# Reworking the global activation-max broadcast at the loop's end, and moving the weight-threshold step within VectorE's tick 0

A Trainium2 kernel in raw Bass, reviewed for correctness before it was run.

## The reference

~~~python
import numpy as np
import jax
import jax.numpy as jnp
def _softmax(x, axis=-1):
    return jax.nn.softmax(x, axis=axis)
def _gelu(x):
    return jax.nn.gelu(x, approximate=True)
def _silu(x):
    return jax.nn.silu(x)
def _sigmoid(x):
    return jax.nn.sigmoid(x)
def _layernorm(x, axis=-1, eps=1e-05):
    m = jnp.mean(x, axis=axis, keepdims=True)
    v = jnp.var(x, axis=axis, keepdims=True)
    return (x - m) / jnp.sqrt(v + eps)
def _scatter_add(tgt, idx, src, axis=0):
    return tgt.at[idx].add(src)
def _segment_sum(src, seg, n):
    return jax.ops.segment_sum(src, seg, n)
kernel_name = 'mk_xattn_ffn_d1_seqx_r4_cf60b7'
def setup_inputs(seed: int=0):
    np.random.seed(seed)
    _w = jnp.asarray
    def _rec_inputs():
        import jax
        import jax.numpy as jnp
        _rk = jax.random.key(seed)
        x = 7.22e-05 + 1 * jax.random.normal(jax.random.fold_in(_rk, 1), (16, 112, 256), jnp.float32)
        _lenS = 112 - jax.random.randint(jax.random.fold_in(_rk, 7), (16,), 0, max(1, 112 // 4) + 1, jnp.int32)
        _lenS2 = 375 - jax.random.randint(jax.random.fold_in(_rk, 8), (16,), 0, max(1, 375 // 4) + 1, jnp.int32)
        _ctx_1024P = jax.random.normal(jax.random.fold_in(_rk, 11), (16, 16, 256), jnp.float32)
        _ctx_1024c = jax.random.dirichlet(jax.random.fold_in(_rk, 511), 0.3 * jnp.ones((16,), jnp.float32), (16, 375))
        _ctx_1024t = jnp.einsum('bsk,bkd->bsd', _ctx_1024c, _ctx_1024P)
        _ctx_1024t = _ctx_1024t * jax.lax.rsqrt(jnp.mean(jnp.square(_ctx_1024t)) + 1e-12) * 0.953939
        ctx_1024 = 4.13588e-05 + 0.999923 * (_ctx_1024t + 0.3 * jax.random.normal(jax.random.fold_in(_rk, 611), (16, 375, 256), jnp.float32))
        return (x, ctx_1024)
    x, ctx_1024 = _rec_inputs()
    def _L0_xattn_setup():
        import jax, jax.numpy as jnp
        import numpy as np
        B, SQ, SK, D = (4, 512, 512, 256)
        key = jax.random.key(seed)
        ks = jax.random.split(key, 8)
        s = 1.0 / np.sqrt(D)
        return {'input_seq': jax.random.normal(ks[0], (B, SQ, D), jnp.float32), 'condition_seq': jax.random.normal(ks[1], (B, SK, D), jnp.float32), 'Wq': jax.random.normal(ks[2], (D, D), jnp.float32) * s, 'bq': jnp.zeros((D,), jnp.float32), 'Wk': jax.random.normal(ks[3], (D, D), jnp.float32) * s, 'bk': jnp.zeros((D,), jnp.float32), 'Wv': jax.random.normal(ks[4], (D, D), jnp.float32) * s, 'bv': jnp.zeros((D,), jnp.float32)}
    _L0_xattn_all = _L0_xattn_setup()
    _L0_xattn_in = {k: v for k, v in _L0_xattn_all.items() if k in ('Wq', 'bq', 'Wk', 'bk', 'Wv', 'bv')}
    del _L0_xattn_all
    def _L0_ffn_setup():
        import jax, jax.numpy as jnp
        import numpy as np
        EPS = 1e-05
        THRESHOLD = 0.7
        QMAX = 127.0
        def _fake_quant_act(x):
            scale = jnp.maximum(jnp.max(jnp.abs(x)), 1e-08) / QMAX
            q = jnp.round(jnp.clip(x / scale, -QMAX, QMAX)) * scale
            return x + jax.lax.stop_gradient(q - x)
        def _ternary_quant_weight(w):
            absw = jnp.abs(w)
            delta = THRESHOLD * jnp.mean(absw)
            mask = (absw > delta).astype(w.dtype)
            alpha = jnp.sum(absw * mask) / jnp.maximum(jnp.sum(mask), 1.0)
            wq = alpha * jnp.sign(w) * mask
            return w + jax.lax.stop_gradient(wq - w)
        key = jax.random.key(seed)
        k1, k2 = jax.random.split(key)
        B, S, D_IN, D_OUT = (4, 2048, 256, 256)
        x = jax.random.normal(k1, (B, S, D_IN), dtype=jnp.float32)
        weight = jax.random.normal(k2, (D_OUT, D_IN), dtype=jnp.float32) * np.sqrt(2.0 / D_IN)
        gamma = jnp.ones((D_IN,), dtype=jnp.float32)
        beta = jnp.zeros((D_IN,), dtype=jnp.float32)
        return {'x': x, 'weight': weight, 'gamma': gamma, 'beta': beta}
    _L0_ffn_all = _L0_ffn_setup()
    _L0_ffn_in = {k: v for k, v in _L0_ffn_all.items() if k in ('weight', 'gamma', 'beta')}
    del _L0_ffn_all
    return {'x': x, 'ctx_1024': ctx_1024, 'L0_xattn_Wq': _L0_xattn_in['Wq'], 'L0_xattn_bq': _L0_xattn_in['bq'], 'L0_xattn_Wk': _L0_xattn_in['Wk'], 'L0_xattn_bk': _L0_xattn_in['bk'], 'L0_xattn_Wv': _L0_xattn_in['Wv'], 'L0_xattn_bv': _L0_xattn_in['bv'], 'L0_ffn_weight': _L0_ffn_in['weight'], 'L0_ffn_gamma': _L0_ffn_in['gamma'], 'L0_ffn_beta': _L0_ffn_in['beta']}
def reference(x, ctx_1024, L0_xattn_Wq, L0_xattn_bq, L0_xattn_Wk, L0_xattn_bk, L0_xattn_Wv, L0_xattn_bv, L0_ffn_weight, L0_ffn_gamma, L0_ffn_beta):
    import jax
    import jax.numpy as jnp
    def _L0_xattn_ref(input_seq, condition_seq, Wq, bq, Wk, bk, Wv, bv):
        import jax, jax.numpy as jnp
        import numpy as np
        B, SQ, SK, D = (4, 512, 512, 256)
        q = jnp.einsum('bsd,ed->bse', input_seq, Wq) + bq
        k = jnp.einsum('btd,ed->bte', condition_seq, Wk) + bk
        v = jnp.einsum('btd,ed->bte', condition_seq, Wv) + bv
        scores = jnp.einsum('bse,bte->bst', q, k)
        attn = jax.nn.softmax(scores, axis=-1)
        attended = jnp.einsum('bst,bte->bse', attn, v)
        return attended
    def _L0_ffn_ref(x, weight, gamma, beta):
        import jax, jax.numpy as jnp
        import numpy as np
        EPS = 1e-05
        THRESHOLD = 0.7
        QMAX = 127.0
        def _fake_quant_act(x):
            scale = jnp.maximum(jnp.max(jnp.abs(x)), 1e-08) / QMAX
            q = jnp.round(jnp.clip(x / scale, -QMAX, QMAX)) * scale
            return x + jax.lax.stop_gradient(q - x)
        def _ternary_quant_weight(w):
            absw = jnp.abs(w)
            delta = THRESHOLD * jnp.mean(absw)
            mask = (absw > delta).astype(w.dtype)
            alpha = jnp.sum(absw * mask) / jnp.maximum(jnp.sum(mask), 1.0)
            wq = alpha * jnp.sign(w) * mask
            return w + jax.lax.stop_gradient(wq - w)
        mu = jnp.mean(x, axis=-1, keepdims=True)
        var = jnp.mean(jnp.square(x - mu), axis=-1, keepdims=True)
        xn = (x - mu) * jax.lax.rsqrt(var + EPS) * gamma + beta
        xq = _fake_quant_act(xn)
        wq = _ternary_quant_weight(weight)
        return jnp.einsum('bsi,oi->bso', xq, wq)
    x = x + _L0_xattn_ref(_layernorm(x, axis=-1), ctx_1024, L0_xattn_Wq, L0_xattn_bq, L0_xattn_Wk, L0_xattn_bk, L0_xattn_Wv, L0_xattn_bv)
    x = x + _L0_ffn_ref(_layernorm(x, axis=-1), L0_ffn_weight, L0_ffn_gamma, L0_ffn_beta)
    return x
_drawn_inputs = setup_inputs
def setup_inputs(seed=0):
    import zlib
    import numpy as np
    out = dict(_drawn_inputs(seed))
    spreads = {'L0_xattn_bq': (0.0, 0.1),
     'L0_xattn_bk': (0.0, 0.1),
     'L0_xattn_bv': (0.0, 0.1),
     'L0_ffn_gamma': (1.0, 0.2),
     'L0_ffn_beta': (0.0, 0.1)}
    factors = {}
    for name, (base, spread) in spreads.items():
        noise = np.random.default_rng([zlib.crc32(name.encode()), seed]).standard_normal(out[name].shape)
        drawn = base * np.exp(spread * noise) if base else spread * noise
        out[name] = jnp.asarray(drawn.astype(out[name].dtype))
    for name, factor in factors.items():
        out[name] = (out[name] * factor).astype(out[name].dtype)
    return out
~~~

## The kernel before

This version passed the check below.

~~~python
from contextlib import ExitStack
import concourse.bass as bass
from concourse import mybir
F32 = mybir.dt.float32
F32R = mybir.dt.float32r
BF16 = mybir.dt.bfloat16
F16 = mybir.dt.float16
ALU = mybir.AluOpType
ACT = mybir.ActivationFunctionType
AX = mybir.AxisListType
P = 128
EPS = 1e-5
QMAX = 127.0
THRESHOLD = 0.7
OFFSET = 1536.0
ROUND = 1.5 * 2.0 ** 23 + 0x6600
def cross_attention_then_ternary_ffn(nc, x, ctx, ctx_t, wqk, wvf, bv, out):
    B, SQ, D = x.shape
    SK = ctx.shape[1]
    KD = D // P
    KT = 3
    TP = SK // KT
    assert SK == KT * TP and TP <= P and D == KD * P and SQ <= P
    ROWS = B * SQ
    W2 = KD * D
    PAIRS = B // 2
    ctx_rows = ctx.rearrange("b (p j) d -> b p (j d)", j=KT)
    with ExitStack() as stack:
        def sb(name, shape, dt=F32):
            return stack.enter_context(nc.sbuf_tensor(name, shape, dt))
        def bank(name):
            return stack.enter_context(nc.psum_tensor(name, [P, 512], F32))
        def sem(name):
            return stack.enter_context(nc.semaphore(name))
        wqk_sb = sb("wqk_sb", [P, 2 * W2 + KD])
        wvf_sb = sb("wvf_sb", [P, 2 * W2 + 2 * KD])
        bv_all = sb("bv_all", [SQ, D])
        wq = wqk_sb[:, 0:W2].rearrange("p (k d) -> p k d", k=KD)
        wk = wqk_sb[:, W2:2 * W2].rearrange("p (k d) -> p k d", k=KD)
        bq = wqk_sb[:, 2 * W2:2 * W2 + KD]
        wv_t = wvf_sb[:, 0:W2]
        w_t = wvf_sb[:, W2:2 * W2]
        gamma = wvf_sb[:, 2 * W2:2 * W2 + KD]
        beta = wvf_sb[:, 2 * W2 + KD:2 * W2 + 2 * KD]
        ident = sb("ident", [P, P])
        ones = sb("ones", [P, P])
        minus_half = sb("minus_half", [SQ, 1])
        eps1, eps2 = sb("eps1", [SQ, 1]), sb("eps2", [SQ, 1])
        gamma_n = sb("gamma_n", [P, KD])
        qk_hi, qk_lo = sb("qk_hi", [P, KD, D], F32R), sb("qk_lo", [P, KD, D], F32R)
        wv_hi, wv_lo = sb("wv_hi", [P, KD, D], F32R), sb("wv_lo", [P, KD, D], F32R)
        qk_b = sb("qk_b", [P, KD])
        x_sb = sb("x_sb", [SQ, B, D])
        x1_sb = sb("x1_sb", [SQ, B, D])
        y_t = sb("y_t", [P, KD, ROWS])
        ctx_t_sb = sb("ctx_t_sb", [P, 2, KD * SK])
        SKE = SK + SK % 2
        ctx_t_hi, ctx_t_lo = sb("ctx_t_hi", [P, 2, KD, SKE], F32R), sb("ctx_t_lo", [P, 2, KD, SKE], F32R)
        ctx_sb = sb("ctx_sb", [TP, 2, KT, D])
        xn = sb("xn", [SQ, 2, D])
        xn_t_hi, xn_t_lo = sb("xn_t_hi", [P, KD, 2, SQ], F32R), sb("xn_t_lo", [P, KD, 2, SQ], F32R)
        q_t_hi, q_t_lo = sb("q_t_hi", [P, KD, 2, SQ], F32R), sb("q_t_lo", [P, KD, 2, SQ], F32R)
        probs = sb("probs", [SQ, 2, SK])
        probs_t = sb("probs_t", [TP, 2, KT, SQ])
        o_t_hi, o_t_lo = sb("o_t_hi", [P, KD * SQ], F32R), sb("o_t_lo", [P, KD * SQ], F32R)
        xbv = sb("xbv", [SQ, 2, D])
        z = sb("z", [SQ, 2, D])
        stats1 = sb("stats1", [SQ, 2, 6])
        stats2 = sb("stats2", [SQ, 2, 6])
        mv1 = sb("mv1", [SQ, 2, 2])
        mv2 = sb("mv2", [SQ, 2, 2])
        ve1 = sb("ve1", [SQ, 2])
        ve2 = sb("ve2", [SQ, 2])
        rstd1 = sb("rstd1", [SQ, 2])
        rstd2 = sb("rstd2", [SQ, 2])
        neg_max = sb("neg_max", [SQ, 2])
        row_sum = sb("row_sum", [SQ, 2])
        inv_sum = sb("inv_sum", [SQ, 2])
        w_abs = sb("w_abs", [P, W2])
        w_sign = sb("w_sign", [P, W2])
        w_sum = sb("w_sum", [P, 1])
        w_delta = sb("w_delta", [P, 1])
        w_kept = sb("w_kept", [P, W2])
        w_count_sum = sb("w_count_sum", [P, 2])
        w_max1 = sb("w_max1", [P, 1])
        w_inv = sb("w_inv", [P, 1])
        w_alpha = sb("w_alpha", [P, 1])
        w_q = sb("w_q", [P, KD, D], F16)
        w_q_sum = sb("w_q_sum", [1, 2, D], F16)
        ones_16 = sb("ones_16", [P, 1], F16)
        minus_offset = sb("minus_offset", [1, SQ], F16)
        y_max = sb("y_max", [P, B])
        y_max_p = sb("y_max_p", [P, 1])
        y_max_1 = sb("y_max_1", [1, 1])
        act_scale = sb("act_scale", [P, 1])
        act_inv = sb("act_inv", [P, 1])
        out_scale = sb("out_scale", [P, 1])
        round_c = sb("round_c", [P, 1])
        y_r = sb("y_r", [P, KD, ROWS])
        y_q = y_r[:, :, :].bitcast(F16).rearrange("p k (s h) -> p k s h", h=2)[:, :, :, 0]
        ffn_sb = sb("ffn_sb", [SQ, 2, 2, D])
        out_sb = sb("out_sb", [SQ, B, D])
        ps_scores = [bank("ps_scores0"), bank("ps_scores1")]
        ps_probs_t, ps_o_t, ps_att = bank("ps_probs_t"), bank("ps_o_t"), bank("ps_att")
        ps_xn_t, ps_q_t, ps_z_t = bank("ps_xn_t"), bank("ps_q_t"), bank("ps_z_t")
        ROUND_BY = {"dve": (0, 4), "act": (1, 3, 5), "pool": (2, 6, 7)}
        FINISH_BY = {"dve": (0, 1, 2, 4, 5, 7), "pool": (3, 6)}
        ps_tail = [ps_scores[0], ps_scores[1], ps_probs_t, ps_xn_t, ps_q_t, ps_o_t, ps_att, ps_z_t]
        LOOP_END = 12
        CTX_T_AHEAD = 3
        STORE_ORDER = (0, 1, 2, 4, 3, 5, 7, 6)
        TAIL_EARLY = 5
        wqk_in, wvf_in, bv_in = sem("wqk_in"), sem("wvf_in"), sem("bv_in")
        x_in = [sem("x_in0"), sem("x_in1"), sem("x_in2")]
        X_PARTS = [(0, 2), (2, 6), (6, B)]
        ctx_t_in = [sem("ctx_t_in0"), sem("ctx_t_in1")]
        ctx_in = [sem("ctx_in0"), sem("ctx_in1")]
        ones_ready, ident_zero, ident_ready = sem("ones_ready"), sem("ident_zero"), sem("ident_ready")
        half_ready, consts_ready = sem("half_ready"), sem("consts_ready")
        qk_in_psum, qk_b_in_psum = sem("qk_in_psum"), sem("qk_b_in_psum")
        qk_hi_ready, qk_lo_ready, qk_b_ready = sem("qk_hi_ready"), sem("qk_lo_ready"), sem("qk_b_ready")
        wv_hi_ready, wv_lo_ready = sem("wv_hi_ready"), sem("wv_lo_ready")
        stats1_done, mv1_ready, ve1_ready, rstd1_ready = sem("stats1_done"), sem("mv1_ready"), sem("ve1_ready"), sem("rstd1_ready")
        xn_ready, xn_t_in_psum, xn_t_hi_ready, xn_t_lo_ready = sem("xn_ready"), sem("xn_t_in_psum"), sem("xn_t_hi_ready"), sem("xn_t_lo_ready")
        q_t_in_psum, q_t_hi_ready, q_t_lo_ready = sem("q_t_in_psum"), sem("q_t_hi_ready"), sem("q_t_lo_ready")
        ctx_t_pad_ready, ctx_t_hi_ready, ctx_t_lo_ready = sem("ctx_t_pad_ready"), sem("ctx_t_hi_ready"), sem("ctx_t_lo_ready")
        scores_ready, neg_max_ready, probs_ready = sem("scores_ready"), sem("neg_max_ready"), sem("probs_ready")
        probs_t_in_psum, probs_t_ready = sem("probs_t_in_psum"), sem("probs_t_ready")
        o_t_in_psum, o_t_hi_ready, o_t_lo_ready = sem("o_t_in_psum"), sem("o_t_hi_ready"), sem("o_t_lo_ready")
        att_in_psum, inv_sum_ready, xbv_ready, x1_ready = sem("att_in_psum"), sem("inv_sum_ready"), sem("xbv_ready"), sem("x1_ready")
        stats2_done, mv2_ready, ve2_ready, rstd2_ready = sem("stats2_done"), sem("mv2_ready"), sem("ve2_ready"), sem("rstd2_ready")
        z_ready, z_t_in_psum, y_t_ready, y_max_ready = sem("z_ready"), sem("z_t_in_psum"), sem("y_t_ready"), sem("y_max_ready")
        w_abs_ready, w_sign_ready, w_total_in_psum = sem("w_abs_ready"), sem("w_sign_ready"), sem("w_total_in_psum")
        w_delta_ready, w_kept_ready, w_counts_in_psum = sem("w_delta_ready"), sem("w_kept_ready"), sem("w_counts_in_psum")
        gamma_n_ready = sem("gamma_n_ready")
        w_q_sum_in_psum, w_q_sum_ready = sem("w_q_sum_in_psum"), sem("w_q_sum_ready")
        w_step, w_alpha_ready = sem("w_step"), sem("w_alpha_ready")
        max_step, max_row_in_psum, max_all_in_psum = sem("max_step"), sem("max_row_in_psum"), sem("max_all_in_psum")
        inv_ready, out_scale_ready = sem("inv_ready"), sem("out_scale_ready")
        rounded = {"act": sem("rounded_act"), "dve": sem("rounded_dve"), "pool": sem("rounded_pool")}
        finished = {"dve": sem("finished_dve"), "pool": sem("finished_pool")}
        ffn_in_psum, ffn_scaled, stored = sem("ffn_in_psum"), sem("ffn_scaled"), sem("stored")
        def at_least(eng, semaphore, n):
            if isinstance(n, int) and n <= 0:
                return
            eng.wait_ge(semaphore, n)
        def half(t):
            return t // 2
        def after_pair(semaphores, by, n):
            name = next(e for e, pairs in by.items() if n in pairs)
            return semaphores[name], by[name].index(n) + 1
        def have(b, lo, hi):
            return not isinstance(b, int) or lo <= b <= hi
        def ticks(eng, first, loop_first, loop_last, last, tick):
            for t in range(first, loop_first):
                tick(t, t % 2)
            with eng.Fori(loop_first // 2, loop_last // 2) as pair:
                tick(2 * pair, 0)
                tick(2 * pair + 1, 1)
            for t in range(loop_last, last):
                tick(t, t % 2)
        def xb(b):
            return x_sb[:, b, :] if isinstance(b, int) else x_sb[:, bass.ds(b, 1), :].rearrange("p o d -> p (o d)")
        def x1b(b):
            return x1_sb[:, b, :] if isinstance(b, int) else x1_sb[:, bass.ds(b, 1), :].rearrange("p o d -> p (o d)")
        def landed(b, par):
            return 16 * (b // 2 + 1) if isinstance(b, int) else 8 * (b - par) + 16
        def y_cols(b, k):
            if isinstance(b, int):
                return y_t[:, k, b * SQ:(b + 1) * SQ]
            return y_t[:, k, bass.ds(b * SQ, SQ)]
        block = stack.enter_context(nc.Block())
        @block.sync
        def _(sp):
            def load_x(n):
                lo, hi = X_PARTS[n]
                sp.dma_start(x_sb[:, lo:hi, :], x[lo:hi].rearrange("b s d -> s b d")).then_inc(x_in[n], 16)
            def of_batch(src, b):
                return src[b] if isinstance(b, int) else src[bass.ds(b, 1)].rearrange("o p n -> p (o n)")
            def load_ctx_t(b, par):
                at_least(sp, ctx_t_lo_ready, b - 1)
                sp.dma_start(ctx_t_sb[:, par, :], of_batch(ctx_t, b)).then_inc(ctx_t_in[par], 16)
            def load_ctx(b, par):
                at_least(sp, o_t_in_psum, b - 1)
                sp.dma_start(ctx_sb[:, par, :, :].rearrange("p j d -> p (j d)"), of_batch(ctx_rows, b)).then_inc(ctx_in[par], 16)
            load_x(0)
            sp.dma_start(wqk_sb[:, :], wqk).then_inc(wqk_in, 16)
            load_x(1)
            load_ctx_t(0, 0)
            sp.dma_start(wvf_sb[:, :], wvf).then_inc(wvf_in, 16)
            load_ctx_t(1, 1)
            load_ctx(0, 0)
            load_x(2)
            sp.dma_start(bv_all[:, :], bv.partition_broadcast(SQ)).then_inc(bv_in, 16)
            load_ctx(1, 1)
            load_ctx_t(2, 0)
            load_ctx_t(3, 1)
            load_ctx_t(4, 0)
            with sp.Fori(1, (B - CTX_T_AHEAD) // 2) as pair:
                for par in range(2):
                    load_ctx(2 * pair + par, par)
                    load_ctx_t(2 * pair + par + CTX_T_AHEAD, (par + CTX_T_AHEAD) % 2)
            for b in range(2 * ((B - CTX_T_AHEAD) // 2), B):
                load_ctx(b, b % 2)
                if b + CTX_T_AHEAD < B:
                    load_ctx_t(b + CTX_T_AHEAD, (b + CTX_T_AHEAD) % 2)
            for n in STORE_ORDER:
                sp.wait_ge(*after_pair(finished, FINISH_BY, n))
                sp.dma_start(out[2 * n:2 * n + 2].rearrange("b s d -> s b d"), out_sb[:, 2 * n:2 * n + 2, :]).then_inc(stored, 16)
            sp.wait_ge(stored, 16 * PAIRS)
        @block.gpsimd
        def _(pool):
            nc.gpsimd.memset(minus_half[:, :], -0.5).then_inc(half_ready, 1)
            nc.gpsimd.memset(eps1[:, :], EPS).then_inc(half_ready, 1)
            nc.gpsimd.memset(eps2[:, :], EPS * EPS / (1.0 + EPS)).then_inc(half_ready, 1)
            nc.gpsimd.memset(ident[:, :], 0.0).then_inc(ident_zero, 1)
            pool.wait_ge(ident_zero, 1)
            nc.gpsimd.affine_select(out=ident[:, :], in_=ident[:, :], compare_op=ALU.not_equal, fill=1.0,
                                    base=0, pattern=[[-1, P]], channel_multiplier=1).then_inc(ident_ready, 1)
            nc.gpsimd.memset(round_c[:, :], ROUND).then_inc(consts_ready, 1)
            nc.gpsimd.memset(ones_16[:, :], 1.0).then_inc(consts_ready, 1)
            nc.gpsimd.memset(minus_offset[:, :], -OFFSET).then_inc(consts_ready, 1)
            if SKE > SK:
                for tile in (ctx_t_hi, ctx_t_lo):
                    for b in range(2):
                        nc.gpsimd.memset(tile[:, b, :, SK:SKE].bitcast(F32), 0.0).then_inc(ctx_t_pad_ready, 1)
            pool.wait_ge(half_ready, 3)
            def low_ctx_t(b, par):
                if have(b, 0, B - 1):
                    at_least(pool, ctx_t_hi_ready, b + 1)
                    nc.gpsimd.tensor_tensor(ctx_t_lo[:, par, :, 0:SK], ctx_t_sb[:, par, :].rearrange("p (k t) -> p k t", k=KD),
                                            ctx_t_hi[:, par, :, 0:SK].bitcast(F32), ALU.subtract).then_inc(ctx_t_lo_ready, 1)
            def tick(t, par):
                other = (par + 1) % 2
                if isinstance(t, int) and t in (-3, -2):
                    low_ctx_t(t + 3, other)
                if have(t + 6, 0, B - 1):
                    p = par
                    at_least(pool, mv1_ready, t + 7)
                    nc.gpsimd.tensor_tensor(ve1[:, p:p + 1], mv1[:, p, 1:2], eps1[:, :], ALU.add).then_inc(ve1_ready, 1)
                    at_least(pool, ve1_ready, t + 7)
                    nc.gpsimd.tensor_tensor(rstd1[:, p:p + 1], ve1[:, p:p + 1], minus_half[:, :], ALU.pow).then_inc(rstd1_ready, 1)
                if have(t, 0, B - 1):
                    at_least(pool, x1_ready, t - 1)
                    nc.gpsimd.tensor_tensor(xbv[:, par, :], xb(t), bv_all[:, :], ALU.add).then_inc(xbv_ready, 1)
                if have(t - 1, 0, B - 1):
                    p = (par + 1) % 2
                    at_least(pool, mv2_ready, t)
                    nc.gpsimd.tensor_tensor(ve2[:, p:p + 1], mv2[:, p, 1:2], eps2[:, :], ALU.add).then_inc(ve2_ready, 1)
                    at_least(pool, ve2_ready, t)
                    nc.gpsimd.tensor_tensor(rstd2[:, p:p + 1], ve2[:, p:p + 1], minus_half[:, :], ALU.pow).then_inc(rstd2_ready, 1)
                if not (isinstance(t, int) and t in (-3, -2)):
                    low_ctx_t(t + 3, other)
            for t in range(-6, 0):
                tick(t, t % 2)
            for part in x_in:
                pool.wait_ge(part, 16)
            pool.wait_ge(bv_in, 16)
            ticks(pool, 0, 2, 10, B + 1, tick)
            pool.wait_ge(inv_ready, 1)
            for n in ROUND_BY["pool"]:
                cols = slice(2 * n * SQ, 2 * (n + 1) * SQ)
                nc.gpsimd.tensor_scalar(y_r[:, :, cols], y_t[:, :, cols], act_inv[:, :], ROUND, ALU.mult, ALU.add)\
                  .then_inc(rounded["pool"], 1)
            for i, n in enumerate(FINISH_BY["pool"]):
                pool.wait_ge(ffn_scaled, i + 1)
                nc.gpsimd.tensor_tensor(out_sb[:, 2 * n:2 * n + 2, :], ffn_sb[:, i % 2, :, :], x1_sb[:, 2 * n:2 * n + 2, :],
                                        ALU.add).then_inc(finished["pool"], 1)
        @block.tensor
        def _(pe):
            def transpose_probs(t, par):
                if have(t, 0, B - 1):
                    at_least(pe, probs_ready, t + 1)
                    at_least(pe, probs_t_ready, t)
                    for j in range(KT):
                        last = nc.tensor.transpose(ps_probs_t[0:TP, j * SQ:(j + 1) * SQ],
                                                   probs[:, par, j * TP:(j + 1) * TP], ident[0:SQ, 0:SQ])
                    last.then_inc(probs_t_in_psum, 1)
            def scores(t, other):
                if have(t + 1, 0, B - 1):
                    at_least(pe, q_t_hi_ready, t + 1 + 2 - other)
                    at_least(pe, ctx_t_lo_ready, t + 2)
                    at_least(pe, probs_ready, t)
                    for i, (q, c) in enumerate(((q_t_hi, ctx_t_hi), (q_t_hi, ctx_t_lo), (q_t_lo, ctx_t_hi))):
                        if i == 2:
                            at_least(pe, q_t_lo_ready, t + 1 + 2 - other)
                        for k in range(KD):
                            last = nc.tensor.matmul(ps_scores[other][0:SQ, 0:SKE], q[:, k, other, :], c[:, other, k, :],
                                                    start=(i == 0 and k == 0), stop=(i == 2 and k == KD - 1))
                    last.then_inc(scores_ready, 1)
            def tick(t, par):
                other = (par + 1) % 2
                if isinstance(t, int) and t == 0:
                    scores(t, other)
                    transpose_probs(t, par)
                else:
                    transpose_probs(t, par)
                    scores(t, other)
                if par == 0 and have(t + 2, 0, B - 1):
                    at_least(pe, xn_t_lo_ready, t + 4)
                    at_least(pe, q_t_lo_ready, t + 2)
                    for m in range(KD):
                        for i, (w, xt) in enumerate(((qk_hi, xn_t_hi), (qk_hi, xn_t_lo), (qk_lo, xn_t_hi))):
                            if isinstance(t, int) and t == -2 and m == 0 and i == 2:
                                pe.wait_ge(qk_lo_ready, KD)
                            for k in range(KD):
                                last = nc.tensor.matmul(ps_q_t[:, 2 * m * SQ:2 * (m + 1) * SQ], w[:, k, m * P:(m + 1) * P],
                                                        xt[:, k, :, :].rearrange("p b s -> p (b s)"),
                                                        start=(i == 0 and k == 0), stop=(i == 2 and k == KD - 1))
                    last.then_inc(q_t_in_psum, 1)
                if have(t - 1, 0, B - 1):
                    at_least(pe, o_t_hi_ready, t)
                    at_least(pe, x1_ready, t - 1)
                    for i, (o, w) in enumerate(((o_t_hi, wv_hi), (o_t_hi, wv_lo), (o_t_lo, wv_hi))):
                        if i == 2:
                            at_least(pe, o_t_lo_ready, t)
                        for k in range(KD):
                            last = nc.tensor.matmul(ps_att[0:SQ, 0:D], o[:, k * SQ:(k + 1) * SQ], w[:, k, :],
                                                    start=(i == 0 and k == 0), stop=(i == 2 and k == KD - 1))
                    last.then_inc(att_in_psum, 1)
                if have(t + 4, 0, B - 1):
                    at_least(pe, xn_ready, t + 5)
                    at_least(pe, xn_t_lo_ready, t + 4)
                    for k in range(KD):
                        last = nc.tensor.transpose(ps_xn_t[:, k * SQ:(k + 1) * SQ], xn[:, par, k * P:(k + 1) * P],
                                                   ident[0:SQ, 0:SQ])
                    last.then_inc(xn_t_in_psum, 1)
                if have(t - 3, 0, B - 1):
                    at_least(pe, z_ready, t - 2)
                    if isinstance(t, int) and t == 3:
                        pe.wait_ge(w_alpha_ready, 1)
                        pe.wait_ge(w_q_sum_ready, 2)
                    at_least(pe, y_t_ready, t - 3)
                    for k in range(KD):
                        last = nc.tensor.transpose(ps_z_t[:, k * SQ:(k + 1) * SQ], z[:, other, k * P:(k + 1) * P],
                                                   ident[0:SQ, 0:SQ])
                    last.then_inc(z_t_in_psum, 1)
                if have(t, 0, B - 1):
                    at_least(pe, probs_t_ready, t + 1)
                    at_least(pe, ctx_in[par], landed(t, par))
                    at_least(pe, o_t_lo_ready, t)
                    for m in range(KD):
                        for j in range(KT):
                            last = nc.tensor.matmul(ps_o_t[:, m * SQ:(m + 1) * SQ], ctx_sb[:, par, j, m * P:(m + 1) * P],
                                                    probs_t[:, par, j, :], start=(j == 0), stop=(j == KT - 1))
                    last.then_inc(o_t_in_psum, 1)
            def keep_warm(bank, n):
                for _ in range(n):
                    nc.tensor.matmul(bank[:, 0:P], ones[:, :], ones[:, :], start=True, stop=True)
            pe.wait_ge(ones_ready, 1)
            keep_warm(ps_z_t, 10)
            pe.wait_ge(ident_ready, 1)
            tick(-4, 0)
            pe.wait_ge(wqk_in, 16)
            for m in range(KD):
                for k in range(KD):
                    last = nc.tensor.matmul(ps_scores[m][:, 0:D], wq[:, k, m * P:(m + 1) * P], wk[:, k, :],
                                            start=(k == 0), stop=(k == KD - 1))
                last.then_inc(qk_in_psum, 1)
            tick(-3, 1)
            for m in range(KD):
                for k in range(KD):
                    last = nc.tensor.matmul(ps_att[:, m:m + 1], wk[:, k, m * P:(m + 1) * P], bq[:, k:k + 1],
                                            start=(k == 0), stop=(k == KD - 1))
            last.then_inc(qk_b_in_psum, 1)
            pe.wait_ge(qk_hi_ready, KD)
            tick(-2, 0)
            pe.wait_ge(qk_b_ready, 1)
            pe.wait_ge(ctx_t_pad_ready, 4)
            tick(-1, 1)
            pe.wait_ge(w_abs_ready, 1)
            nc.tensor.matmul(ps_z_t[:, 0:1], ones[:, :], w_sum[:, :], start=True, stop=True).then_inc(w_total_in_psum, 1)
            tick(0, 0)
            pe.wait_ge(wv_lo_ready, 1)
            tick(1, 1)
            tick(2, 0)
            pe.wait_ge(w_kept_ready, 3)
            nc.tensor.matmul(ps_z_t[:, 2:4], ones[:, :], w_count_sum[:, :], start=True, stop=True).then_inc(w_counts_in_psum, 1)
            pe.wait_ge(consts_ready, 3)
            for k in range(KD):
                last = nc.tensor.matmul(ps_z_t[0:1, D:2 * D], ones_16[:, :], w_q[:, k, :], start=(k == 0), stop=(k == KD - 1))
            last.then_inc(w_q_sum_in_psum, 1)
            tick(3, 1)
            ticks(pe, 4, 4, LOOP_END, B, tick)
            keep_warm(ps_scores[0], 4)
            tick(B, 0)
            keep_warm(ps_scores[0], 3)
            tick(B + 1, 1)
            keep_warm(ps_scores[0], 6)
            tick(B + 2, 0)
            def take_off_offset(n):
                nc.tensor.matmul(ps_tail[n][0:SQ, :], minus_offset[:, :], w_q_sum[:, :, :].rearrange("p b d -> p (b d)"),
                                 start=True, stop=False, skip_group_check=True)
            for n in range(TAIL_EARLY):
                take_off_offset(n)
            keep_warm(ps_o_t, 2)
            pe.wait_ge(max_step, 1)
            nc.tensor.transpose(ps_att[0:1, 0:P], y_max_p[:, :], ident[:, :]).then_inc(max_row_in_psum, 1)
            keep_warm(ps_o_t, 2)
            pe.wait_ge(max_step, 2)
            nc.tensor.matmul(ps_z_t[:, 0:1], ones[0:1, :], y_max_1[:, :], start=True, stop=True).then_inc(max_all_in_psum, 1)
            keep_warm(ps_o_t, 4)
            for n in range(PAIRS):
                if n == TAIL_EARLY:
                    pe.wait_ge(out_scale_ready, 1)
                if n >= TAIL_EARLY:
                    take_off_offset(n)
                pe.wait_ge(*after_pair(rounded, ROUND_BY, n))
                for b in (2 * n, 2 * n + 1):
                    for k in range(KD):
                        last = nc.tensor.matmul(ps_tail[n][0:SQ, (b % 2) * D:(b % 2 + 1) * D],
                                                y_q[:, k, b * SQ:(b + 1) * SQ], w_q[:, k, :],
                                                start=False, stop=(b % 2 == 1 and k == KD - 1), skip_group_check=True)
                last.then_inc(ffn_in_psum, 1)
        @block.scalar
        def _(act):
            def high_ctx_t(t, other):
                if have(t + 3, 0, B - 1):
                    at_least(act, ctx_t_in[other], landed(t + 3, other))
                    at_least(act, scores_ready, t + 2)
                    nc.scalar.copy(ctx_t_hi[:, other, :, 0:SK], ctx_t_sb[:, other, :].rearrange("p (k t) -> p k t", k=KD))\
                      .then_inc(ctx_t_hi_ready, 1)
            def high_xn_t(t, par):
                if have(t + 4, 0, B - 1):
                    at_least(act, xn_t_in_psum, t + 5)
                    nc.scalar.copy(xn_t_hi[:, :, par, :], ps_xn_t[:, 0:KD * SQ].rearrange("p (k s) -> p k s", k=KD))\
                      .then_inc(xn_t_hi_ready, 1)
            def exponentials(t, other):
                if have(t + 1, 0, B - 1):
                    at_least(act, neg_max_ready, t + 2)
                    at_least(act, inv_sum_ready, t)
                    nc.scalar.activation(probs[:, other, :], ps_scores[other][0:SQ, 0:SK], ACT.Exp,
                                         bias=neg_max[:, other:other + 1],
                                         accum_out=row_sum[:, other:other + 1]).then_inc(probs_ready, 1)
            def affine(b):
                at_least(act, z_t_in_psum, b + 1)
                for k in range(KD):
                    last = nc.scalar.activation(y_cols(b, k), ps_z_t[:, k * SQ:(k + 1) * SQ], ACT.Identity,
                                                bias=beta[:, k:k + 1], scale=gamma_n[:, k:k + 1])
                last.then_inc(y_t_ready, 1)
            def tick(t, par):
                other = (par + 1) % 2
                if have(t - 1, 0, B - 1):
                    at_least(act, o_t_in_psum, t)
                    nc.scalar.copy(o_t_hi[:, :], ps_o_t[:, 0:KD * SQ]).then_inc(o_t_hi_ready, 1)
                if have(t, 0, B - 1):
                    at_least(act, probs_t_in_psum, t + 1)
                    nc.scalar.copy(probs_t[:, par, :, :].rearrange("p j s -> p (j s)"),
                                   ps_probs_t[0:TP, 0:KT * SQ]).then_inc(probs_t_ready, 1)
                if have(t - 4, 0, B - 1) and not (isinstance(t, int) and t > LOOP_END):
                    affine(t - 4)
                head = isinstance(t, int) and t <= 0
                if head and t == 0:
                    high_ctx_t(t - 1, par)
                if head and t == -2:
                    high_ctx_t(t, other)
                if par == 0 and have(t + 2, 0, B - 1):
                    at_least(act, q_t_in_psum, half(t) + 2)
                    for m in range(KD):
                        nc.scalar.activation(q_t_hi[:, m, :, :].rearrange("p b s -> p (b s)"), ps_q_t[:, 2 * m * SQ:2 * (m + 1) * SQ],
                                             ACT.Identity, bias=qk_b[:, m:m + 1]).then_inc(q_t_hi_ready, 1)
                if head:
                    high_xn_t(t, par)
                    exponentials(t, other)
                else:
                    exponentials(t, other)
                    high_xn_t(t, par)
                if not (head and t in (-2, -1)):
                    high_ctx_t(t, other)
                if isinstance(t, int) and t >= LOOP_END and have(t - 3, 0, B - 1):
                    affine(t - 3)
            tick(-4, 0)
            for m in range(KD):
                act.wait_ge(qk_in_psum, m + 1)
                nc.scalar.copy(qk_hi[:, m, :], ps_scores[m][:, 0:D]).then_inc(qk_hi_ready, 1)
            tick(-3, 1)
            act.wait_ge(qk_b_in_psum, 1)
            nc.scalar.copy(qk_b[:, :], ps_att[:, 0:KD]).then_inc(qk_b_ready, 1)
            act.wait_ge(qk_b_ready, 1)
            act.wait_ge(wvf_in, 16)
            nc.scalar.copy(wv_hi[:, :, :].rearrange("p k d -> p (k d)"), wv_t).then_inc(wv_hi_ready, 1)
            tick(-2, 0)
            nc.scalar.activation(w_abs[:, :], w_t, ACT.Abs, accum_out=w_sum[:, :]).then_inc(w_abs_ready, 1)
            tick(-1, 1)
            tick(0, 0)
            tick(1, 1)
            nc.scalar.activation(w_sign[:, :], w_t, ACT.Sign).then_inc(w_sign_ready, 1)
            nc.scalar.mul(gamma_n[:, :], gamma, (1.0 + EPS) ** -0.5).then_inc(gamma_n_ready, 1)
            act.wait_ge(gamma_n_ready, 1)
            ticks(act, 2, 4, LOOP_END, B + 3, tick)
            act.wait_ge(inv_ready, 1)
            act.wait_ge(consts_ready, 3)
            def scale_ffn(i, n):
                act.wait_ge(ffn_in_psum, n + 1)
                nc.scalar.activation(ffn_sb[:, i, :, :].rearrange("p b d -> p (b d)"), ps_tail[n][0:SQ, :], ACT.Copy,
                                     scale=out_scale[0:SQ, :]).then_inc(ffn_scaled, 1)
            for n in ROUND_BY["act"]:
                cols = slice(2 * n * SQ, 2 * (n + 1) * SQ)
                nc.scalar.activation(y_r[:, :, cols], y_t[:, :, cols], ACT.Identity,
                                     bias=round_c[:, :], scale=act_inv[:, :]).then_inc(rounded["act"], 1)
            act.wait_ge(out_scale_ready, 1)
            for i, n in enumerate(FINISH_BY["pool"]):
                scale_ffn(i, n)
        @block.vector
        def _(dve):
            nc.vector.memset(ones[:, :], 1.0).then_inc(ones_ready, 1)
            def low_xn_t(t, par):
                if have(t + 4, 0, B - 1):
                    at_least(dve, xn_t_hi_ready, t + 5)
                    nc.vector.tensor_tensor(xn_t_lo[:, :, par, :], ps_xn_t[:, 0:KD * SQ].rearrange("p (k s) -> p k s", k=KD),
                                            xn_t_hi[:, :, par, :].bitcast(F32), ALU.subtract).then_inc(xn_t_lo_ready, 1)
            def low_q_t(t, par):
                if par == 0 and have(t + 2, 0, B - 1):
                    for m in range(KD):
                        at_least(dve, q_t_hi_ready, t + 4)
                        nc.vector.scalar_tensor_tensor(out=q_t_lo[:, m, :, :].rearrange("p b s -> p (b s)"),
                                                       in0=ps_q_t[:, 2 * m * SQ:2 * (m + 1) * SQ], scalar=qk_b[:, m:m + 1],
                                                       in1=q_t_hi[:, m, :, :].rearrange("p b s -> p (b s)").bitcast(F32),
                                                       op0=ALU.add, op1=ALU.subtract).then_inc(q_t_lo_ready, 1)
            def normalise(b, par):
                if have(b, 0, B - 1):
                    at_least(dve, rstd2_ready, b + 1)
                    at_least(dve, z_t_in_psum, b - 1)
                    nc.vector.tensor_scalar(z[:, par, :], x1b(b), mv2[:, par, 0:1], rstd2[:, par:par + 1],
                                            ALU.subtract, ALU.mult).then_inc(z_ready, 1)
            def negative_max(t, other):
                if have(t + 1, 0, B - 1):
                    at_least(dve, scores_ready, t + 2)
                    nc.vector.tensor_reduce(neg_max[:, other:other + 1], ps_scores[other][0:SQ, 0:SK], AX.X, ALU.max,
                                            negate=True).then_inc(neg_max_ready, 1)
            def weight_threshold():
                dve.wait_ge(w_total_in_psum, 1)
                nc.vector.tensor_scalar(w_delta[:, :], ps_z_t[:, 0:1], 1.0 / (D * D), THRESHOLD, ALU.mult, ALU.mult).then_inc(w_delta_ready, 1)
                dve.wait_ge(w_delta_ready, 1)
                nc.vector.tensor_scalar(w_kept[:, :], w_abs[:, :], w_delta[:, :], None, ALU.is_gt, ALU.add,
                                        accum_out=w_count_sum[:, 0:1]).then_inc(w_kept_ready, 1)
            def weight_scale():
                dve.wait_ge(w_counts_in_psum, 1)
                dve.wait_ge(w_q_sum_in_psum, 1)
                nc.vector.tensor_scalar(w_max1[:, :], ps_z_t[:, 2:3], 1.0, None, ALU.max).then_inc(w_step, 1)
                for i in range(2):
                    nc.vector.tensor_copy(w_q_sum[:, i, :], ps_z_t[0:1, D:2 * D]).then_inc(w_q_sum_ready, 1)
                dve.wait_ge(w_step, 1)
                nc.vector.reciprocal(w_inv[:, :], w_max1[:, :]).then_inc(w_step, 1)
                dve.wait_ge(w_step, 2)
                nc.vector.tensor_tensor(w_alpha[:, :], ps_z_t[:, 3:4], w_inv[:, :], ALU.mult).then_inc(w_alpha_ready, 1)
            def x1_stats(t, other):
                if have(t - 1, 0, B - 1):
                    nc.vector.bn_stats(stats2[:, other, :], x1b(t - 1)).then_inc(stats2_done, 1)
            def x1_aggregate(t, other):
                if have(t - 1, 0, B - 1):
                    nc.vector.bn_aggr(mv2[:, other, :], stats2[:, other, :]).then_inc(mv2_ready, 1)
            def tick(t, par):
                other = (par + 1) % 2
                if have(t - 1, 0, B - 1):
                    at_least(dve, o_t_hi_ready, t)
                    nc.vector.tensor_tensor(o_t_lo[:, :], ps_o_t[:, 0:KD * SQ], o_t_hi[:, :].bitcast(F32),
                                            ALU.subtract).then_inc(o_t_lo_ready, 1)
                if isinstance(t, int) and t == 3:
                    weight_scale()
                if isinstance(t, int) and t > LOOP_END:
                    normalise(t - 2, par)
                if isinstance(t, int) and t == -1:
                    negative_max(t, other)
                    low_xn_t(t, par)
                if isinstance(t, int) and t == -2:
                    low_q_t(t, par)
                if have(t + 5, 0, B - 1):
                    at_least(dve, rstd1_ready, t + 6)
                    at_least(dve, xn_t_in_psum, t + 4)
                    nc.vector.tensor_scalar(xn[:, other, :], xb(t + 5), mv1[:, other, 0:1], rstd1[:, other:other + 1],
                                            ALU.subtract, ALU.mult).then_inc(xn_ready, 1)
                if have(t + 6, 0, B - 1):
                    if isinstance(t, int):
                        for n, (lo, hi) in enumerate(X_PARTS):
                            if lo == t + 6:
                                dve.wait_ge(x_in[n], 16)
                    nc.vector.bn_stats(stats1[:, par, :], xb(t + 6)).then_inc(stats1_done, 1)
                if have(t + 6, 0, B - 1):
                    at_least(dve, stats1_done, t + 7)
                if not (isinstance(t, int) and t == -1):
                    negative_max(t, other)
                if not (isinstance(t, int) and t > LOOP_END):
                    normalise(t - 2, par)
                if have(t + 6, 0, B - 1):
                    nc.vector.bn_aggr(mv1[:, par, :], stats1[:, par, :]).then_inc(mv1_ready, 1)
                if isinstance(t, int) and t == 0:
                    weight_threshold()
                if have(t - 1, 0, B - 1):
                    at_least(dve, xbv_ready, t)
                    at_least(dve, inv_sum_ready, t)
                    at_least(dve, att_in_psum, t)
                    nc.vector.scalar_tensor_tensor(out=x1b(t - 1), in0=ps_att[0:SQ, 0:D], scalar=inv_sum[:, other:other + 1],
                                                   in1=xbv[:, other, :], op0=ALU.mult, op1=ALU.add).then_inc(x1_ready, 1)
                    at_least(dve, x1_ready, t)
                if isinstance(t, int):
                    x1_stats(t, other)
                    if have(t - 1, 0, B - 1):
                        at_least(dve, stats2_done, t)
                    x1_aggregate(t, other)
                if not (isinstance(t, int) and t == -2):
                    low_q_t(t, par)
                if have(t - 4, 0, B - 1):
                    at_least(dve, y_t_ready, t - 3)
                    if isinstance(t, int):
                        src, dst = y_t[:, :, (t - 4) * SQ:(t - 3) * SQ], y_max[:, t - 4:t - 3]
                    else:
                        src, dst = y_t[:, :, bass.ds((t - 4) * SQ, SQ)], y_max[:, bass.ds(t - 4, 1)]
                    nc.vector.tensor_reduce(dst, src, AX.XY, ALU.max, apply_absolute_value=True).then_inc(y_max_ready, 1)
                if not isinstance(t, int):
                    x1_stats(t, other)
                if not (isinstance(t, int) and t in (-3, -1)):
                    low_xn_t(t, par)
                if have(t - 1, 0, B - 1):
                    at_least(dve, stats2_done, t)
                if have(t, 0, B - 1):
                    at_least(dve, probs_ready, t + 1)
                    nc.vector.reciprocal(inv_sum[:, par:par + 1], row_sum[:, par:par + 1]).then_inc(inv_sum_ready, 1)
                if not isinstance(t, int):
                    x1_aggregate(t, other)
            for t in range(-6, -3):
                tick(t, t % 2)
            for m in range(KD):
                dve.wait_ge(qk_hi_ready, m + 1)
                nc.vector.tensor_tensor(qk_lo[:, m, :], ps_scores[m][:, 0:D], qk_hi[:, m, :].bitcast(F32),
                                        ALU.subtract).then_inc(qk_lo_ready, 1)
            low_xn_t(-3, 1)
            tick(-3, 1)
            dve.wait_ge(wv_hi_ready, 1)
            nc.vector.tensor_tensor(wv_lo[:, :, :].rearrange("p k d -> p (k d)"), wv_t,
                                    wv_hi[:, :, :].rearrange("p k d -> p (k d)").bitcast(F32), ALU.subtract).then_inc(wv_lo_ready, 1)
            tick(-2, 0)
            tick(-1, 1)
            tick(0, 0)
            tick(1, 1)
            dve.wait_ge(w_kept_ready, 1)
            nc.vector.scalar_tensor_tensor(out=w_kept[:, :], in0=w_abs[:, :], scalar=w_delta[:, :], in1=w_abs[:, :],
                                           op0=ALU.is_gt, op1=ALU.mult, accum_out=w_count_sum[:, 1:2]).then_inc(w_kept_ready, 1)
            dve.wait_ge(w_sign_ready, 1)
            nc.vector.scalar_tensor_tensor(out=w_q[:, :, :].rearrange("p k d -> p (k d)"), in0=w_abs[:, :], scalar=w_delta[:, :],
                                           in1=w_sign[:, :], op0=ALU.is_gt, op1=ALU.mult).then_inc(w_kept_ready, 1)
            tick(2, 0)
            tick(3, 1)
            ticks(dve, 4, 4, 10, B + 4, tick)
            dve.wait_ge(y_max_ready, B)
            nc.vector.tensor_reduce(y_max_p[:, :], y_max[:, :], AX.X, ALU.max).then_inc(max_step, 1)
            dve.wait_ge(max_row_in_psum, 1)
            nc.vector.tensor_reduce(y_max_1[:, :], ps_att[0:1, 0:P], AX.X, ALU.max).then_inc(max_step, 1)
            dve.wait_ge(max_all_in_psum, 1)
            nc.vector.tensor_scalar(act_scale[:, :], ps_z_t[:, 0:1], 1e-8, 1.0 / QMAX, ALU.max, ALU.mult).then_inc(max_step, 1)
            dve.wait_ge(max_step, 3)
            nc.vector.reciprocal(act_inv[:, :], act_scale[:, :]).then_inc(inv_ready, 1)
            nc.vector.tensor_tensor(out_scale[:, :], act_scale[:, :], w_alpha[:, :], ALU.mult).then_inc(out_scale_ready, 1)
            dve.wait_ge(inv_ready, 1)
            dve.wait_ge(out_scale_ready, 1)
            for n in ROUND_BY["dve"]:
                cols = slice(2 * n * SQ, 2 * (n + 1) * SQ)
                nc.vector.tensor_scalar(y_r[:, :, cols], y_t[:, :, cols], act_inv[:, :], ROUND, ALU.mult, ALU.add)\
                  .then_inc(rounded["dve"], 1)
            for n in FINISH_BY["dve"]:
                dve.wait_ge(ffn_in_psum, n + 1)
                nc.vector.scalar_tensor_tensor(out=out_sb[:, 2 * n:2 * n + 2, :], in0=ps_tail[n][0:SQ, :].rearrange("p (b d) -> p b d", b=2),
                                               scalar=out_scale[0:SQ, :], in1=x1_sb[:, 2 * n:2 * n + 2, :],
                                               op0=ALU.mult, op1=ALU.add).then_inc(finished["dve"], 1)
def kernel(x, ctx_1024, L0_xattn_Wq, L0_xattn_bq, L0_xattn_Wk, L0_xattn_bk, L0_xattn_Wv, L0_xattn_bv,
           L0_ffn_weight, L0_ffn_gamma, L0_ffn_beta):
    import numpy as np
    import concourse.bacc as bacc
    from concourse.bass_utils import run_bass_kernel_spmd
    B, SQ, D = x.shape
    SK = ctx_1024.shape[1]
    KD, KT = D // P, 3
    def halves(w_t):
        return np.asarray(w_t).reshape(KD, P, -1).transpose(1, 0, 2).reshape(P, -1)
    x = np.asarray(x)
    ctx = np.asarray(ctx_1024)
    ctx_t = ctx.reshape(B, SK // KT, KT, KD, P).transpose(0, 4, 3, 2, 1).reshape(B, P, KD * SK)
    wqk = np.concatenate([np.asarray(L0_xattn_Wq).reshape(P, KD * D), np.asarray(L0_xattn_Wk).reshape(P, KD * D),
                          np.asarray(L0_xattn_bq).reshape(P, KD)], axis=1)
    wvf = np.concatenate([halves(np.asarray(L0_xattn_Wv).T), halves(np.asarray(L0_ffn_weight).T),
                          halves(np.asarray(L0_ffn_gamma)[:, None]), halves(np.asarray(L0_ffn_beta)[:, None])], axis=1)
    arrays = {"x": x, "ctx": ctx, "ctx_t": ctx_t, "wqk": wqk, "wvf": wvf, "bv": np.asarray(L0_xattn_bv)}
    arrays = {n: np.ascontiguousarray(a) for n, a in arrays.items()}
    nc = bacc.Bacc("TRN2", target_bir_lowering=False, num_devices=1)
    args = [nc.dram_tensor(n, a.shape, mybir.dt.from_np(a.dtype), kind="ExternalInput").ap() for n, a in arrays.items()]
    out = nc.dram_tensor("out", x.shape, F32, kind="ExternalOutput").ap()
    cross_attention_then_ternary_ffn(nc, *args, out)
    return run_bass_kernel_spmd(nc, [arrays], core_ids=[0]).results[0]["out"]
~~~

## The change

The activation quantiser needs the largest |y| on every partition. Instead of transposing the per-partition maxima to one row, reducing it, and broadcasting the result with a second matmul, one matmul with a column-broadcast stationary operand and the identity as moving operand puts all 128 maxima on every partition. A single reduction then yields the maximum everywhere, saving a VectorE–TensorE round trip on the critical tail. The ternary weight threshold also moves behind the low half of the query projection in tick 0, so that the attention chain gets VectorE first.

~~~diff
--- before.py
+++ after.py
@@ -90,9 +90,9 @@
         ones_16 = sb("ones_16", [P, 1], F16)
         minus_offset = sb("minus_offset", [1, SQ], F16)
         y_max = sb("y_max", [P, B])
         y_max_p = sb("y_max_p", [P, 1])
-        y_max_1 = sb("y_max_1", [1, 1])
+        y_max_all = sb("y_max_all", [P, 1])
         act_scale = sb("act_scale", [P, 1])
         act_inv = sb("act_inv", [P, 1])
         out_scale = sb("out_scale", [P, 1])
         round_c = sb("round_c", [P, 1])
@@ -134,9 +134,9 @@
         w_delta_ready, w_kept_ready, w_counts_in_psum = sem("w_delta_ready"), sem("w_kept_ready"), sem("w_counts_in_psum")
         gamma_n_ready = sem("gamma_n_ready")
         w_q_sum_in_psum, w_q_sum_ready = sem("w_q_sum_in_psum"), sem("w_q_sum_ready")
         w_step, w_alpha_ready = sem("w_step"), sem("w_alpha_ready")
-        max_step, max_row_in_psum, max_all_in_psum = sem("max_step"), sem("max_row_in_psum"), sem("max_all_in_psum")
+        max_step, max_row_in_psum = sem("max_step"), sem("max_row_in_psum")
         inv_ready, out_scale_ready = sem("inv_ready"), sem("out_scale_ready")
         rounded = {"act": sem("rounded_act"), "dve": sem("rounded_dve"), "pool": sem("rounded_pool")}
         finished = {"dve": sem("finished_dve"), "pool": sem("finished_pool")}
         ffn_in_psum, ffn_scaled, stored = sem("ffn_in_psum"), sem("ffn_scaled"), sem("stored")
@@ -394,13 +394,11 @@
             for n in range(TAIL_EARLY):
                 take_off_offset(n)
             keep_warm(ps_o_t, 2)
             pe.wait_ge(max_step, 1)
-            nc.tensor.transpose(ps_att[0:1, 0:P], y_max_p[:, :], ident[:, :]).then_inc(max_row_in_psum, 1)
-            keep_warm(ps_o_t, 2)
-            pe.wait_ge(max_step, 2)
-            nc.tensor.matmul(ps_z_t[:, 0:1], ones[0:1, :], y_max_1[:, :], start=True, stop=True).then_inc(max_all_in_psum, 1)
-            keep_warm(ps_o_t, 4)
+            nc.tensor.matmul(ps_att[:, 0:P], y_max_p[:, :].to_broadcast([P, P]), ident[:, :], start=True, stop=True)\
+              .then_inc(max_row_in_psum, 1)
+            keep_warm(ps_o_t, 6)
             for n in range(PAIRS):
                 if n == TAIL_EARLY:
                     pe.wait_ge(out_scale_ready, 1)
                 if n >= TAIL_EARLY:
@@ -583,10 +581,8 @@
                 if not (isinstance(t, int) and t > LOOP_END):
                     normalise(t - 2, par)
                 if have(t + 6, 0, B - 1):
                     nc.vector.bn_aggr(mv1[:, par, :], stats1[:, par, :]).then_inc(mv1_ready, 1)
-                if isinstance(t, int) and t == 0:
-                    weight_threshold()
                 if have(t - 1, 0, B - 1):
                     at_least(dve, xbv_ready, t)
                     at_least(dve, inv_sum_ready, t)
                     at_least(dve, att_in_psum, t)
@@ -599,8 +595,10 @@
                         at_least(dve, stats2_done, t)
                     x1_aggregate(t, other)
                 if not (isinstance(t, int) and t == -2):
                     low_q_t(t, par)
+                if isinstance(t, int) and t == 0:
+                    weight_threshold()
                 if have(t - 4, 0, B - 1):
                     at_least(dve, y_t_ready, t - 3)
                     if isinstance(t, int):
                         src, dst = y_t[:, :, (t - 4) * SQ:(t - 3) * SQ], y_max[:, t - 4:t - 3]
@@ -644,11 +642,11 @@
             ticks(dve, 4, 4, 10, B + 4, tick)
             dve.wait_ge(y_max_ready, B)
             nc.vector.tensor_reduce(y_max_p[:, :], y_max[:, :], AX.X, ALU.max).then_inc(max_step, 1)
             dve.wait_ge(max_row_in_psum, 1)
-            nc.vector.tensor_reduce(y_max_1[:, :], ps_att[0:1, 0:P], AX.X, ALU.max).then_inc(max_step, 1)
-            dve.wait_ge(max_all_in_psum, 1)
-            nc.vector.tensor_scalar(act_scale[:, :], ps_z_t[:, 0:1], 1e-8, 1.0 / QMAX, ALU.max, ALU.mult).then_inc(max_step, 1)
+            nc.vector.tensor_reduce(y_max_all[:, :], ps_att[:, 0:P], AX.X, ALU.max).then_inc(max_step, 1)
+            dve.wait_ge(max_step, 2)
+            nc.vector.tensor_scalar(act_scale[:, :], y_max_all[:, :], 1e-8, 1.0 / QMAX, ALU.max, ALU.mult).then_inc(max_step, 1)
             dve.wait_ge(max_step, 3)
             nc.vector.reciprocal(act_inv[:, :], act_scale[:, :]).then_inc(inv_ready, 1)
             nc.vector.tensor_tensor(out_scale[:, :], act_scale[:, :], w_alpha[:, :], ALU.mult).then_inc(out_scale_ready, 1)
             dve.wait_ge(inv_ready, 1)
~~~

## The check

The check is the build for the chip, then a run in the instruction-level simulator with its race detector on. The run must end, and the outputs must be finite and agree with the reference within bounds. The ways it can end:

A. it passes
B. a data race: two accesses to the same memory (SBUF, PSUM or DRAM) that nothing orders, a PSUM bank conflict among them
C. a semaphore race: a wait that different increments can meet, or an increment or clear that is not ordered with a wait and can change what the wait sees
D. deadlock or hang: instructions wait on each other for ever, whether the build finds the cycle, the simulator stops, or the run times out
E. NaN or inf turns up in an output or on the way
F. wrong values: finite, but they differ from the reference by more than the check allows
G. a read of memory that was never written or still holds another tile's data, or an access out of bounds
H. the build refuses the kernel: no space, an operand or instruction that the hardware rules do not allow, or a check of the builder such as low-precision accumulation
I. the chip stops the program with an error

## The review, before the run

**New max path, arithmetic.** The operands are `y_max_p[:, :].to_broadcast([P, P])` and `ident`. A matmul computes lhsT.T @ rhs, so out[m, n] = Σk y_max_p[k]·ident[k, n] = y_max_p[n] on each of the 128 rows. The reduce over `ps_att[:, 0:P]` along X gives the same global maximum on all partitions, the [P, 1] shape that `act_scale` needs. Each sum has one nonzero term and the inputs are finite, so no NaN arises. The old path also passed the value through an fp32 matmul, against `ones[0:1, :]`, so this is no new precision class.

**Operand legality.** The stationary operand is fp32, 128 partitions by 128 columns with a free step of 0. The output is 128 fp32 columns of one bank, and the moving operand is [128, 128]. Dim 0 still steps one row, and reading an element repeatedly is harmless. This broadcast weight is the only form the kernel has not used before, so it deserves the least trust.

**`ps_att`.**
- The write now covers 128 partitions instead of one. Its last earlier reader is the x1 update of batch 15. PE waits `max_step` ≥ 1, which follows `y_max_ready` = B, hence `y_t_ready`, `z_ready` and `x1_ready`.
- DVE reads the bank after `max_row_in_psum`.
- The next writer is `take_off_offset(6)`. Since 6 ≥ `TAIL_EARLY`, it comes after `pe.wait_ge(out_scale_ready, 1)`, and `out_scale` follows the reduce through `max_step` 2 and 3.
- Both the new matmul and the tail group begin with `start=True`, so no stale written-bits are added to.

**`ps_z_t`, `ps_o_t`.** `ps_z_t[:, 0:1]` is no longer used in the tail. Its next write is `take_off_offset(7)`, behind `out_scale_ready` and therefore behind the last affine read. `keep_warm(ps_o_t, 6)` follows PE's wait for `o_t_lo_ready` = B, and that read follows `o_t_hi_ready`, so both readers are done.

**`max_step`.** There are three increments, all from DVE in order: `y_max_p`, `y_max_all`, `act_scale`. PE waits for 1, and the second increment cannot come until PE's matmul is done. DVE waits for 2 before reading `y_max_all` and for 3 before reading `act_scale`, so both same-engine read-after-writes are covered. `max_all_in_psum` and `y_max_1` have no remaining uses.

**`w_alpha`.** It is read for `out_scale` without a direct wait. PE waited for `w_alpha_ready` at t = 3 before the z transposes, and DVE has since waited on `z_t_in_psum`, so the order holds through PE.

**Moved threshold, deadlock.** At t = 0 the x1 blocks are inactive, so the real change is `low_q_t(0, 0)` before `weight_threshold()`. The former waits `q_t_hi_ready` ≥ 4, which is two increments at t = −2 and two at t = 0. ACT needs `q_t_in_psum` = 2. PE's tick 0 needs `q_t_hi_ready` 2, `ctx_t_lo_ready` 2, `q_t_lo_ready` 2, `probs_ready` 1 and `xn_t_lo_ready` 4. The fourth `xn_t_lo` comes from DVE's tick −1. None of these needs `w_delta` or `w_kept`. The `w_total_in_psum` matmul precedes PE's tick 0. There is no cycle.

**Moved threshold, hazards.**
- `q_t_lo` is overwritten after `q_t_hi_ready` 4, which follows PE's q projection. PE issues that after `scores(0)`, the last reader of the old halves.
- `weight_threshold` reads `ps_z_t[:, 0:1]`. The next PE write to that bank is the counts matmul, behind `w_kept_ready` ≥ 3, whose first increment follows the `w_delta` read.
- The z transposes wait for `w_alpha_ready`.
- `w_kept`'s second write waits for `w_kept_ready` ≥ 1, after tick 1.

**Uninitialised reads.** All of `ps_att[:, 0:P]` is written before the reduce, and `y_max` is complete by the `y_max_ready` wait for B.

Chances: A 92%, B 2%, C 1%, D 1%, E 0.5%, F 1%, G 0.5%, H 1.5%, I 0.5%.
Forecast: A.

## The result

The version passed the check.

## Which parts matter

Each of these was run through the same check:

- the change without its part at lines 138 to 138 (from `max_step, max_row_in_psum, max_all_in_psum = sem("max_step"), sem("max`) of the kernel before: passed the check

## Why

The check passed. The only other run kept the old semaphore line at line 138, with `max_all_in_psum` still allocated but never incremented or waited on. It passed too, so deleting that semaphore is cleanup. No run isolates the two substantive edits, so what follows is read from the code; each slip is marked "not run".

**One matmul replaces transpose, reduce and broadcast.** With `y_max_p[:, :].to_broadcast([P, P])` stationary and `ident` moving, out[m, n] is the sum over k of y_max_p[k] · ident[k, n], which is y_max_p[n] on every row m. The reduce over `ps_att[:, 0:P]` then gives the same maximum on all 128 partitions, as `act_inv[:, :]` needs. At most one product in each sum is nonzero.

The full-height write matters. In the loop `ps_att` is written only on `[0:SQ, 0:D]`, with SQ = 112, and the bias matmuls wrote columns 0 and 1 on all partitions. Had the old one-row transpose stayed while the reduce took all rows, rows 1 to 111 would have reduced leftover attention values. Rows 112 to 127 would have read columns never written (not run).

**The new same-engine dependence.** Formerly PE's broadcast matmul stood between the two VectorE instructions, and `dve.wait_ge(max_all_in_psum, 1)` ordered them. Now `y_max_all` goes straight from one VectorE instruction to the next, and `dve.wait_ge(max_step, 2)` carries that edge. The counts are 1 after `y_max_p`, 2 after `y_max_all`, 3 after `act_scale`. All three come from VectorE, so each wait has one meaning. The Trainium skill's VectorE page reports stale reads between consecutive Vector instructions with no semaphore. Deleting the old wait without a replacement would leave this pair unordered (not run).

**Reuse of the banks.** PE's max matmul writes `ps_att` after `pe.wait_ge(max_step, 1)`. That increment follows all x1 reads of the bank in VectorE's stream and the chain through `dve.wait_ge(y_max_ready, B)`. `ps_att` is `ps_tail[6]`, and 6 is not below `TAIL_EARLY = 5`. Its next PE write therefore follows `pe.wait_ge(out_scale_ready, 1)`, hence the reduce. Raising `TAIL_EARLY` to 7 would let the offset matmul for pair 6 go first, and the max matmul, with `start=True`, would overwrite its first 128 columns and clear the written-bits of the rest (not run). `keep_warm(ps_o_t, 6)` uses a bank whose last readers PE has awaited through `o_t_lo_ready`.

**The moved threshold.** At t = 0 the x1 blocks are inactive, so `low_q_t` is the only working step that now precedes `weight_threshold()`. It waits for `q_t_hi_ready` ≥ 4: two increments at t = -2 and two at t = 0.

In PE's code the `w_total_in_psum` matmul stands before `tick(0, 0)`. The counts matmul, which needs `w_kept_ready` ≥ 3, stands after `tick(2, 0)`. ScalarE, GpSimd and the sync engine have no wait on `w_delta_ready` or `w_kept_ready`. PE's query projection in tick 0 therefore depends on nothing the threshold produces, and the delay closes no cycle. A tick 0 that needed `w_delta` before the projection would have closed one (not run).

`ps_z_t[:, 0:1]` stays intact meanwhile. The next PE write to that bank waits for `w_kept_ready`, whose first increment comes after the `w_delta` read.

**What is not settled.** No run has only one of the two edits, and no run drops the new wait. No timing is shown, so the intended saving is unproven.

## On a chip

The simulator pass does not show how a chip handles a stationary fp32 operand read with a free step of 0; nothing shown measures that case, and the step limits on the TensorE page concern fast weight load, which excludes fp32, and the fp8 DoubleRow mode. It also leaves open whether the shorter max chain saves time, for which nothing is shown.

## The review in hindsight

The review forecast A and was right. The deciding steps were writing out the product, "out[m, n] = Σk y_max_p[k]·ident[k, n]", and counting `max_step` as 1, 2, 3, with the wait for 2 placed before the read of `y_max_all`. It also found the one active step the threshold moved across and traced PE's needs in tick 0 without meeting `w_delta`.

There is one small gap. In the deadlock check it lists PE's needs, but not the waits ScalarE meets in its own tick 0 before the `q_t_hi` copies: `probs_t_in_psum` ≥ 1, and in `high_ctx_t(t - 1, par)` the landing of `ctx_t` and `scores_ready` ≥ 1. None of them depends on the threshold: `scores_ready` 1 comes from PE's tick -1, and the probability transpose stands before the projection in PE's tick 0. The conclusion is unaffected.

It named the broadcast stationary operand as the place to trust least, which was reasonable: it is the only operand form new to the kernel, and its legality could not be settled from the code alone. The pass closes it for the build and the simulator.

## What to carry to other kernels

When an edit removes a trip through another engine, look for the pair of instructions on the remaining engine that the trip used to order, and check that a wait now stands between them; the VectorE page reports stale reads when none does. When a result grows from one row to all partitions, check that every row and column the reader takes is freshly written, and that the bank's next writer waits for that reader. When a step is moved later in one engine's stream, list what the other engines need before they can release the step now ahead of it.
